# A change to a kernel

A Trainium2 kernel in raw Bass. Each change is traced through the code before it is run; then its result is given, and at the end why.

## The inputs

From the reference program:

~~~python
kernel_name = 'mk_sandwich_d1_jaxref_r4_a225a8'
_drawn_inputs = setup_inputs
def setup_inputs(seed: int=0):
    np.random.seed(seed)
    _w = jnp.asarray
    def _L0_attn_setup():
        import jax, jax.numpy as jnp
        import numpy as np
        import math
        B, N, D, H = (8, 1024, 256, 16)
        DH = D // H
        key = jax.random.key(seed)
        k1, k2, k3, k4 = jax.random.split(key, 4)
        s = 1.0 / math.sqrt(D)
        return {'x': jax.random.normal(k1, (B, N, D), dtype=jnp.float32), 'Wqk': jax.random.normal(k2, (D, D), dtype=jnp.float32) * s, 'Wv': jax.random.normal(k3, (D, D), dtype=jnp.float32) * s, 'Wo': jax.random.normal(k4, (D, D), dtype=jnp.float32) * s, 'tau': jnp.ones((H, 1, 1), dtype=jnp.float32)}
    _L0_attn_in = _L0_attn_setup()
    def _L0_ffn_setup():
        import jax, jax.numpy as jnp
        import numpy as np
        import math
        D_MODEL = 256
        D_FF = 1024
        NUM_EXPERTS = 8
        NUM_SHARED = 1
        E_ROUTED = NUM_EXPERTS - NUM_SHARED
        TOP_K = 2
        CAP_FACTOR = 1.25
        B, S = (4, 512)
        T = B * S
        CAPACITY = math.ceil(CAP_FACTOR * T * TOP_K / E_ROUTED)
        SHARED_SCALE = 1.0
        def _layernorm(x, g, b, eps=1e-05):
            mu = jnp.mean(x, axis=-1, keepdims=True)
            var = jnp.mean((x - mu) ** 2, axis=-1, keepdims=True)
            return (x - mu) * jax.lax.rsqrt(var + eps) * g + b
        key = jax.random.key(seed)
        ks = jax.random.split(key, 10)
        s = 0.02
        return {'x': jax.random.normal(ks[0], (B, S, D_MODEL), dtype=jnp.float32), 'ln_g': jnp.ones((D_MODEL,), jnp.float32), 'ln_b': jnp.zeros((D_MODEL,), jnp.float32), 'Wr': jax.random.normal(ks[1], (D_MODEL, E_ROUTED), jnp.float32) * s, 'W1': jax.random.normal(ks[2], (E_ROUTED, D_MODEL, D_FF), jnp.float32) * s, 'W3': jax.random.normal(ks[3], (E_ROUTED, D_MODEL, D_FF), jnp.float32) * s, 'W2': jax.random.normal(ks[4], (E_ROUTED, D_FF, D_MODEL), jnp.float32) * s, 'W1s': jax.random.normal(ks[5], (D_MODEL, D_FF), jnp.float32) * s, 'W3s': jax.random.normal(ks[6], (D_MODEL, D_FF), jnp.float32) * s, 'W2s': jax.random.normal(ks[7], (D_FF, D_MODEL), jnp.float32) * s}
    _L0_ffn_in = _L0_ffn_setup()
    _d = {'L0_attn_x': _L0_attn_in['x'], 'L0_attn_Wqk': _L0_attn_in['Wqk'], 'L0_attn_Wv': _L0_attn_in['Wv'], 'L0_attn_Wo': _L0_attn_in['Wo'], 'L0_attn_tau': _L0_attn_in['tau'], 'L0_ffn_ln_g': _L0_ffn_in['ln_g'], 'L0_ffn_ln_b': _L0_ffn_in['ln_b'], 'L0_ffn_Wr': _L0_ffn_in['Wr'], 'L0_ffn_W1': _L0_ffn_in['W1'], 'L0_ffn_W3': _L0_ffn_in['W3'], 'L0_ffn_W2': _L0_ffn_in['W2'], 'L0_ffn_W1s': _L0_ffn_in['W1s'], 'L0_ffn_W3s': _L0_ffn_in['W3s'], 'L0_ffn_W2s': _L0_ffn_in['W2s']}
    _x0 = _d['L0_attn_x']
    _d['L0_attn_x'] = jax.random.normal(jax.random.fold_in(jax.random.key(seed), 1), (4, 2048, 256), dtype=_x0.dtype)
    del _x0
    return _d
def setup_inputs(seed=0):
    import zlib
    import numpy as np
    out = dict(_drawn_inputs(seed))
    spreads = {'L0_attn_tau': (1.0, 0.2), 'L0_ffn_ln_g': (1.0, 0.2), 'L0_ffn_ln_b': (0.0, 0.1)}
    factors = {}
    for name, (base, spread) in spreads.items():
        noise = np.random.default_rng([zlib.crc32(name.encode()), seed]).standard_normal(out[name].shape)
        drawn = base * np.exp(spread * noise) if base else spread * noise
        out[name] = jnp.asarray(drawn.astype(out[name].dtype))
    for name, factor in factors.items():
        out[name] = (out[name] * factor).astype(out[name].dtype)
    return out
~~~

## The kernel

This version passes the check below. Parts that the changes do not touch are left out, as marked.

~~~python
from contextlib import ExitStack
import numpy as np
import concourse.bass as bass
from concourse import mybir
ALU = mybir.AluOpType
ACT = mybir.ActivationFunctionType
AX = mybir.AxisListType
F32 = mybir.dt.float32
F32R = mybir.dt.float32r
BF16 = mybir.dt.bfloat16
I32 = mybir.dt.int32
U32 = mybir.dt.uint32
P = 128
EPS = 1e-5
BIG = 3.0e38
OPEN = 4
TOP_K = 2
NOMINAL_TOKENS = 4 * 512
class Chain:
    def __init__(self, eng, sem, base):
        self.eng, self.sem, self.base, self.n = eng, sem, base, 0
    def step(self, ins):
        self.n += 1
        ins.then_inc(self.sem, 1)
    def settle(self):
        self.eng.wait_ge(self.sem, self.base + self.n)
    def link(self, ins):
        self.step(ins)
        self.settle()
def sandwich_kernel(nc, x_in, Wqk, Wv, Wo, tau, ln_g, ln_b, Wr, W1, W3, W2, W1s, W3s, W2s, x_turned, out):
    B, N, D = x_in.shape
    T = B * N
    H = tau.shape[0]
    DH = D // H
    KC = D // P
    HB = P // DH
# ... lines 37 to 41 left out
    GW = GT * P
    NT = T // P
    NG = T // GW
    GB = N // GW
# ... lines 46 to 51 left out
    UW = D + 2
# ... lines 53 to 73 left out
    with ExitStack() as ctx:
# ... lines 75 to 78 left out
        bank = [ctx.enter_context(nc.psum_tensor(f"bank{i}", [P, 512], F32)) for i in range(8)]
        ident = sb("ident", [P, P])
        ones = sb("ones", [P, P])
        zrow = sb("zrow", [P, D])
        onesb = sb("onesb", [P, P], BF16)
        earlier = sb("earlier", [P, P], BF16)
        identb = sb("identb", [P, P], BF16)
        headmask = sb("headmask", [P, HB, DH])
# ... lines 87 to 95 left out
        wqk = sb("wqk", [P, KC, D])
        wvo = sb("wvo", [P, 2, KC, D])
        wvT, wo = wvo[:, 0, :, :], wvo[:, 1, :, :]
# ... lines 99 to 115 left out
        own = sb("u", [P, GT * UW])
        hr = sb("hr", [P, KC, GW])
# ... lines 118 to 130 left out
        flat4 = lambda a: a.rearrange("p t d -> p (t d)")
# ... lines 132 to 136 left out
        nothing = sb("nothing", [P, 1])
# ... lines 138 to 164 left out
        rstd2 = sb("rstd2", [P, GT])
        veA = sb("veA", [P, GT])
        gs = flat4(ln_o[:, :, :]).rearrange("p (k j) -> p k j", k=KC)
# ... lines 168 to 173 stand in the diff
        m_lo = sb("m_lo", [P, KC, D], F32R)
        blank = early[:, 0:SPARE * UW]
        lgq = sb("lg", [P, 2 * GT, QUAD])
# ... lines 177 to 182 left out
        lost = sb("lost", [P, 2 * GT, 2, E])
        carry = sb("carry", [P, 2, E])
        pos = sb("pos", [P, 2 * GT, 2])
# ... lines 186 to 191 stand in the diff
        unfilled = once(lost)[:, 0:E * ST].rearrange("p (e s) -> p e s", s=ST)
        toblank = once(lost)[:, E * ST:2 * E * ST]
        gidx = sb("gidx", [P, E * ST], U32)
# ... lines 195 to 226 left out
        m_chain = sem("m_chain")
        m_pe = sem("m_pe")
        m_act = sem("m_act")
        m_dve = sem("m_dve")
# ... lines 231 to 252 left out
        lg_ps = sem("lg_ps")
# ... lines 254 to 271 left out
        h_out = sem("h_out")
# ... lines 273 to 302 left out
        t_half = sem("t_half")
        t_end = sem("t_end")
# ... lines 305 to 311 stand in the diff
                self.n, self.slot, self.wset, self.widths = n, slot, wset, widths
                self.landed, self.expert, self.w = landed, expert, sum(widths)
# ... lines 314 to 320 left out
        def shared_chunk(b, j, wide=False):
            c = Chunk(b * GB + j, (j + HELD) % 2, 0, [P] * GT, b * H_LOADS + 16 * j, PIECES, wide=wide)
# ... lines 323 to 330 left out
        def held_chunk(h):
            return Chunk(FIRST + 2 * E + h, h % 2, 0, [P] * GT, (B - 1) * H_LOADS + 16 * (GB - HELD + h),
# ... lines 333 to 368 left out
        def put(b, origin, q, names):
            for name, at in names:
# ... lines 371 to 384 stand in the diff
        R_NAMES = ("r_top", "r_next", "u_count", "u_slot", "u_place")
        def put_routing(b, origin, pairs, firsts, apart):
# ... lines 387 to 390 left out
        for name, places in X_FIRST_AT:
            for q, at in enumerate(places):
                put(0, -BEFORE, q, [(name, at)])
        put(0, -BEFORE, 0, zip(M_STEPS, M_FIRST_AT))
        put(0, -BEFORE, 0, [("scale_taus", 25)])
        for j, at in enumerate((17, 19, 19, 29, 33, 34)):
            put(0, -BEFORE, j, [("w_first", at)])
        for j, at in enumerate((19, 24, 24, 34, 38, 38)):
# ... lines 399 to 403 left out
        for q, places in enumerate(((-14, -13, -12, -12, -11, -10, -8, -7, -6, 1, 2),
# ... lines 405 to 410 left out
        X_AT, M_AT, MIX_AT = (None, 14, 72, 131), (None, 34, 93, 152), (None, 46, 107, 164)
# ... lines 412 to 438 left out
        def _(sp):
# ... lines 440 to 445 left out
            def load_piece(w, j, up, dn, stage):
# ... lines 447 to 449 left out
                if j < 4:
                    src = up[j // 2][(j % 2) * P:(j % 2 + 1) * P, :]
                    dst = stage[j % 3]
                else:
                    src = dn[j - 4]
                    dst = stage[j % 3]
                sp.dma_start(dst, src).then_inc(stage_in[j % 3], 16)
# ... lines 457 to 494 left out
            def store_h(b, q):
                if q > 0:
                    sp.wait_ge(hT_ok, OPEN + b * (2 * GB) + (2 * q + 2))
                    sp.sem_inc(sp_go, 1)
                    sp.dma_start(hT_d[b * GB + q], flat_h(hr)).then_inc(h_out, 16)
# ... lines 500 to 511 left out
            def load_h(b, j):
                n = b * GB + j
                sp.wait_ge(h_out, OPEN + b * H_LOADS + 16 * j)
# ... lines 515 to 517 left out
                if j == 1:
                    sp.wait_ge(lg_ps, OPEN + b * GB + 1)
# ... lines 520 to 526 left out
            def weight(dst, src, done):
                sp.dma_start(dst if dst is tsb else dst[:, :, :],
                             src.rearrange("(k p) n -> p k n", p=P)).then_inc(done, 16)
# ... lines 530 to 543 left out
            with nc.allow_non_contiguous_dma(reason="vectors of 256 values"):
                for dst, src in ((gcol, ln_g), (bcol, ln_b)):
                    sp.dma_start(dst[:, :], src.rearrange("(k p) -> p k", p=P)).then_inc(vec_in, 16)
                for h in range(HB):
                    src = tau.rearrange("(k h) a b -> (a b) h k", h=HB)[:, h, :]
                    sp.dma_start(taus[h * DH:(h + 1) * DH, :], src.broadcast_to([DH, KC])).then_inc(tau_in, 16)
# ... lines 550 to 600 left out
        def _(pool):
# ... lines 602 to 654 left out
            def u_send(t):
                def step(b, q):
                    if t == 0:
                        pool.wait_ge(r_slot, OPEN + b * 2 + (q // 2 + 1))
                        if q > 1:
                            pool.wait_ge(sent[q - 2], b * SENT + SENT)
                        else:
                            pool.wait_ge(sent[q + 2], b * SENT)
                        pool.sem_inc(pool_go, 1)
                    for c in range(2):
                        pool.indirect_dma_start(sent_d, bass.IndirectOffsetOnAxis(ap=sendto[:, q, t, c:c + 1], axis=0),
                                                u[q][:, t, :], None).then_inc(sent[q], 16)
# ... lines 667 to 747 left out
            def last_sum(g):
# ... lines 749 to 751 left out
                pool.indirect_dma_start(out_near, bass.IndirectOffsetOnAxis(ap=outidx[:, GROUP[g]:GROUP[g] + 1], axis=0),
                                        flat4(y), None, compute_op=ALU.add).then_inc(t_out[g % TY], 16)
# ... lines 754 to 767 left out
        def _(act_e):
            s = nc.scalar
            def x_high(b, q):
                act_e.wait_ge(xn_ok, OPEN + b * GB + (q + 1))
                act_e.wait_ge(g_done, OPEN + b * GB + q - 1)
                s.activation(xx[q % 2][:, :, 0, :], xnorm[q % 2][:, :, :], ACT.Copy).then_inc(xhi_ok, 1)
            def x_keep(b, q):
# ... lines 775 to 777 left out
                s.activation(xT_hi[:, :, cols], turned_at(b, q), ACT.Copy).then_inc(xthi_ok, 1)
            def m_step(dst, src, ready, count, func=ACT.Copy):
                def step(b, q):
                    act_e.wait_ge(ready, b * (MP if ready is m_pe else MD) + count)
                    s.activation(dst, src, func).then_inc(m_act, 1)
                return step
            def m_gram(b, q):
                act_e.wait_ge(g_done, OPEN + b * GB + GB)
                act_e.wait_ge(x2_ok, OPEN + b * GB)
                if b == 0:
                    s.activation(gf[:, 0, :], bank[4][:, 0:D], ACT.Copy).then_inc(m_act, 1)
# ... lines 789 to 798 stand in the diff
                for t in range(GT):
                    ins = s.activation(ln_o[:, t, :], bank[o_bank(b, q) + t // 2][:, (t % 2) * D:(t % 2 + 1) * D],
# ... lines 801 to 804 left out
            def u_keep(k):
                def step(b, q):
                    if opens(b, q) and k == 1:
                        return
                    act_e.wait_ge(ut_ps, OPEN + b * (2 * GB) + (2 * q + k + 1))
                    act_e.wait_ge(lg_ps, OPEN + b * GB + q)
                    if b == 0 and q == 0:
                        act_e.wait_ge(vec_in, 48)
                    if q == 0:
                        act_e.wait_ge(hlo_ok, b * GB)
                    else:
                        act_e.wait_ge(h_out, OPEN + b * H_LOADS + 16 * (q - 1))
                    if opens(b, q):
                        s.activation(h_hi[:, shared_chunk(0, 0).slot, 0, :], bank[6][:, :], ACT.Identity,
                                     scale=gcol[:, 0:1], bias=bcol[:, 0:1]).then_inc(first_hi, 1)
# ... lines 820 to 831 stand in the diff
                    act_e.wait_ge(ht_ps, OPEN + c.x * 2 + (k + 1))
                    act_e.wait_ge(hlo_ok, c.n)
                    s.activation(hfull[:, k, 0:c.w], bank[7][:, 0:c.w], ACT.Identity,
                                 scale=gcol[:, k:k + 1], bias=bcol[:, k:k + 1]).then_inc(hf_ok, 1)
                if k == KC - 1:
# ... lines 837 to 844 left out
                    s.activation(chunk_h(h_hi, c), chunk_from(c), ACT.Copy).then_inc(hhi_ok, 1)
            def high_piece(w, j, wset, stage):
# ... lines 847 to 852 left out
                hi, lo, src = piece(j, wset, stage)
                act_e.wait_ge(stage_in[j % 3], w * 32 + 16 * (j // 3 + 1))
                s.activation(hi, src, ACT.Copy).then_inc(w_hi, 1)
            def high(c, m):
                act_e.wait_ge(act_ok, OPEN + c.n * FM + (m + 1))
                act_e.wait_ge(dn_done, OPEN + c.n * FM + (m - 3))
                s.activation(act_hi[:, m % 4, 0:c.w], act[:, m % 2, 0:c.w], ACT.Copy).then_inc(ahi_ok, 1)
# ... lines 860 to 894 left out
            s.activation(wvT[:, :, :].rearrange("p k d -> p (k d)"), bank[6][:, :], ACT.Copy).then_inc(wvT_ok, 1)
            steps["w_first"] = lambda b, j: high_piece(0, j, 0, stage_first)
            def h_first(b, q):
                slot = shared_chunk(0, 0).slot
                act_e.wait_ge(hT_ok, OPEN + 2)
                s.activation(h_hi[:, slot, 1, :], hfull[:, 1, :], ACT.Copy).then_inc(hhi_ok, 1)
# ... lines 901 to 940 left out
        def _(pe):
            t_ = nc.tensor
# ... lines 943 to 946 left out
            def x_gram(b, q):
# ... lines 948 to 953 left out
                for t in range(GT):
                    for k in range(KC):
# ... lines 956 to 959 left out
                        ins = t_.matmul(bank[4 + k][:, o:c], a[:, k * P:(k + 1) * P], a[:, o:c],
                                        start=(q == 0 and t == 0), stop=(q == GB - 1 and t == GT - 1))
                ins.then_inc(g_done, 1)
            def m_turn(b, q):
                pe.wait_ge(m_act, OPEN + b * MA + 1)
                if b == 0:
                    pe.wait_ge(wvT_ok, 1)
                else:
                    pe.wait_ge(r_read, OPEN + b * 2)
                    for k, c in ((0, 0), (0, 1), (1, 1)):
                        t_.transpose(bank[6][:, k * D + c * P:k * D + (c + 1) * P], gs[:, c, D + k * P:D + (k + 1) * P],
# ... lines 971 to 977 stand in the diff
                if b == 0:
                    pe.wait_ge(const_in, 32)
                    pe.wait_ge(m_chain, 1)
                else:
                    pe.wait_ge(m_dve, b * MD + 1)
                for c in (1, 0):
# ... lines 984 to 1019 stand in the diff
                elif q > 1:
                    pe.wait_ge(lno_ok, OPEN + (1 if q == 2 else 3))
                for t in range(GT):
# ... lines 1023 to 1028 stand in the diff
                        ins.then_inc(o_half, 1)
                ins.then_inc(o_ok, 1)
            def first_turn(k):
                if k == 0:
                    pe.wait_ge(u_half, 1)
                    for c in range(KC):
                        for t in range(GT // 2):
                            t_.transpose(bank[6 + c][:, t * P:(t + 1) * P], u[0][:, t, c * P:(c + 1) * P], ident[:, :])
                    pe.wait_ge(u_ok, OPEN + 1)
                for t in range(GT // 2, GT):
                    ins = t_.transpose(bank[6 + k][:, t * P:(t + 1) * P], u[0][:, t, k * P:(k + 1) * P], ident[:, :])
                ins.then_inc(ut_ps, 1)
            def u_turn(k):
                def step(b, q):
                    if opens(b, q):
                        first_turn(k)
                        return
                    if k == 0:
                        pe.wait_ge(u_ok, OPEN + b * GB + (q + 1))
                        pe.wait_ge(hT_ok, OPEN + b * (2 * GB) + 2 * q)
                        if q == GB - 1:
                            pe.wait_ge(r_read, OPEN + b * 2 + 1)
                    else:
                        pe.wait_ge(lg_ok, OPEN + b * GB + q)
                    for t in range(GT):
                        ins = t_.transpose(bank[6 + k][:, t * P:(t + 1) * P], u[q][:, t, k * P:(k + 1) * P], ident[:, :])
                    ins.then_inc(ut_ps, 1)
                return step
            def u_route(b, q):
# ... lines 1058 to 1067 left out
                ins.then_inc(lg_ps, 1)
# ... lines 1069 to 1094 left out
            def turn(c, k):
# ... lines 1096 to 1137 left out
            def body(prev, c, nxt, between=lambda place: None):
                first_wide = c.wide and prev is not None and not prev.wide
                for m in range(FM):
                    up(c, m, first_wide)
                    between(2 * m)
                    if m in (4, 5) and nxt is not None and nxt.expert is not None:
                        turn(nxt, m - 4)
# ... lines 1145 to 1155 left out
            for k in range(KC):
                for c in range(KC):
                    ins = t_.matmul(bank[6][:, k * D:(k + 1) * D], tsb[:, c, k * P:(k + 1) * P], center[:, c, :],
                                    start=(c == 0), stop=(c == KC - 1))
            ins.then_inc(wvT_ps, 1)
            def keep_clock(step, n):
                def paced(b, q):
                    step(b, q)
                    for _ in range(n.get((b, q), 0)):
# ... lines 1165 to 1172 stand in the diff
                attend(opening_steps, place)
            for prev, c, nxt in first_chunks():
                body(prev, c, nxt, lambda place: attend(steps, 2 * FM * c.n + place))
# ... lines 1176 to 1193 left out
        def _(dve):
# ... lines 1195 to 1207 left out
            def x_stats(b, q):
# ... lines 1209 to 1212 left out
                ch = Chain(dve, a_chain, (b * GB + q) * 2)
                x = x_from(b, q)
                stats(ch, lambda t: x[:, t, :], stX[:, q % 2, :, :], mvX[:, q % 2, :, :])
                v.tensor_scalar(veX[:, q, :], mvX[:, q % 2, :, 1], EPS, None, ALU.add).then_inc(a_var, 1)
            def x_norm(b, q):
# ... lines 1218 to 1224 left out
                for t in range(GT):
                    ins = v.tensor_scalar(xnorm[q % 2][:, t, :], x_from(b, q)[:, t, :], mvX[:, q % 2, t, 0:1],
                                          rstdX[:, q % 2, t:t + 1],
                                          ALU.subtract, ALU.mult)
                ins.then_inc(xn_ok, 1)
            def x_low(b, q):
                cols = slice(q * GW, (q + 1) * GW)
# ... lines 1232 to 1239 stand in the diff
                if b == 0:
                    dve.wait_ge(g_done, OPEN + GB)
                    ch.step(v.tensor_copy(gf[:, 1, P:D], bank[5][:, P:D]))
                    return
                dve.wait_ge(m_act, OPEN + b * MA + 1)
                dve.wait_ge(sent[0], b * SENT)
                dve.wait_ge(ut_ps, OPEN + b * (2 * GB))
                v.tensor_tensor(gf[:, 1, P:D], gs[:, 1, P:D], gs[:, 1, D + P:2 * D], ALU.add)
                v.tensor_copy(gf[:, 1, 0:P], gs[:, 1, D:D + P])
                ch.step(v.tensor_tensor(gf[:, 0, :], gs[:, 0, 0:D], gs[:, 0, D:2 * D], ALU.add))
            def m_sym(b, q):
                dve.wait_ge(m_chain, b * M_STEPS + 1)
                dve.wait_ge(m_pe, b * MP + 1)
                if b == 0:
# ... lines 1254 to 1273 stand in the diff
                ch.link(ins)
                ch.link(v.tensor_reduce(small[:, 1, :], lc[:, :, :], AX.X, ALU.max))
                for k in range(KC):
                    ins = v.tensor_scalar(lc[:, k, :], lc[:, k, :], small[:, 1, k:k + 1], None, ALU.subtract)
                ins.then_inc(m_dve, 1)
            def m_softmax(b, q):
                ch = Chain(dve, m_chain, b * M_STEPS + M_AT["softmax"])
                dve.wait_ge(m_act, OPEN + b * MA + 4)
# ... lines 1282 to 1299 stand in the diff
                    if opens(b, q) and t == 0:
                        dve.wait_ge(o_half, 1)
# ... lines 1302 to 1304 left out
                v.scalar_tensor_tensor(out=veB[:, :], in0=veX[:, q, :], scalar=EPS, in1=mvB[:, :, 1],
                                       op0=ALU.mult, op1=ALU.add).then_inc(b_var, 1)
            def o_norm(b, q):
                dve.wait_ge(b_rstd, b * GB + (q + 1))
                v.scalar_tensor_tensor(out=nbiasB[:, :], in0=mvB[:, :, 0], scalar=-1.0, in1=rstdB[:, :],
                                       op0=ALU.mult, op1=ALU.mult).then_inc(b_nb, 1)
            def x_part(b, q):
                dve.wait_ge(xhi_ok, OPEN + (b - 1) * GB + (q + 1))
                v.tensor_tensor(xx[q % 2][:, :, 1, :], xnorm[q % 2][:, :, :], xx[q % 2][:, :, 0, :].bitcast(F32),
                                ALU.subtract).then_inc(xlo_ok, 1)
            def add_half(h):
                dve.wait_ge((lno_half, lno_ok)[h], (1, OPEN + 1)[h])
                cut = slice(2 * h, 2 * h + 2)
                v.tensor_tensor(x2[:, 0, cut, :], ln_o[:, cut, :], x2[:, 0, cut, :], ALU.add).then_inc((x2_half, x2_ok)[h], 1)
                dve.wait_ge((x2_half, x2_ok)[h], (1, OPEN + 1)[h])
            def o_add(b, q):
# ... lines 1321 to 1325 left out
                v.tensor_tensor(x2[:, q % 2, :, :], ln_o[:, :, :], x2[:, q % 2, :, :], ALU.add).then_inc(x2_ok, 1)
            def u_stats(b, q):
# ... lines 1328 to 1332 left out
                v.tensor_scalar(ve2[:, :], mv2[:, :, 1], 1.0 + EPS, EPS * EPS, ALU.mult, ALU.add).then_inc(b_var2, 1)
            def u_norm(b, q):
# ... lines 1335 to 1341 left out
                elif q == 0:
                    dve.wait_ge(m_pe, MP)
# ... lines 1344 to 1353 left out
            def first_keep(b, q):
                if opens(b, q):
                    dve.wait_ge(ut_ps, OPEN + 2)
                    dve.wait_ge(vec_in, 48)
                    v.tensor_scalar(hfull[:, 1, :], bank[7][:, :], gcol[:, 1:2], bcol[:, 1:2],
                                    ALU.mult, ALU.add).then_inc(hT_ok, 1)
            R_STEPS, S_STEPS = 9, 8
            def u_copy(b, q):
                g = b * GB + q
                dve.wait_ge(lg_ps, OPEN + g + 1)
# ... lines 1364 to 1373 left out
            def r_top(b, pair):
# ... lines 1375 to 1377 left out
                v.scalar_tensor_tensor(out=lg, in0=oh[:, :, 0, :], scalar=-BIG, in1=lg,
                                       op0=ALU.mult, op1=ALU.add).then_inc(r_top_ok, 1)
# ... lines 1380 to 1386 left out
            def u_slot(b, pair):
# ... lines 1388 to 1390 left out
                ch.link(v.tensor_tensor(place_of[:, :, :, :], counts[pair].rearrange("p (t c e) -> p t c e", c=2, e=E), over_t,
                                        ALU.add))
                ch.link(v.tensor_tensor(carry[:, :, :], carry[:, :, :], totals[pair].rearrange("p (c e) -> p c e", e=E),
                                        ALU.add))
                dve.sem_inc(r_read, 1)
            def u_place(b, pair):
                ch = Chain(dve, s_chain, (b * 2 + pair) * S_STEPS + 2)
                by_tile = lambda a: a.rearrange("p t c e -> p (t c) e")
                ch.link(v.scalar_tensor_tensor(out=by_tile(lost[:, :, :, :]), in0=by_tile(place_of[:, :, :, :]),
                                               scalar=float(ROOM),
                                               in1=lostid[:, :, :].rearrange("p g (t b) -> p (g t) b", b=1
                                                                             ).broadcast_to([P, 2 * GT * 2, E]),
                                               op0=ALU.is_ge, op1=ALU.mult))
                ch.link(v.scalar_tensor_tensor(out=place_of[:, :, :, :], in0=place_of[:, :, :, :], scalar=float(ROOM - 1),
                                               in1=base[:, :, :].rearrange("p (a c) e -> p a c e", a=1
                                                                           ).broadcast_to([P, 2 * GT, 2, E]),
                                               op0=ALU.min, op1=ALU.add))
                ch.link(v.tensor_tensor(place_of[:, :, :, :], place_of[:, :, :, :], lost[:, :, :, :], ALU.max))
                ch.link(v.tensor_tensor(place_of[:, :, :, :], place_of[:, :, :, :], oh[:, :, :, :], ALU.mult))
                ch.link(v.tensor_reduce(pos[:, :, :], place_of[:, :, :, :], AX.X, ALU.add))
                ch.step(v.tensor_copy(sendto[:, 2 * pair:2 * pair + 2, :, :].rearrange("p q t c -> p (q t) c"),
                                      pos[:, :, :]))
# ... lines 1413 to 1419 stand in the diff
            def low_piece(w, j, wset, stage):
                hi, lo, src = piece(j, wset, stage)
                dve.wait_ge(w_hi, w * PIECES + (j + 1))
                v.tensor_tensor(lo, src, hi.bitcast(F32), ALU.subtract).then_inc(w_lo, 1)
            def prep(c):
# ... lines 1425 to 1433 left out
                v.tensor_tensor(chunk_h(h_lo, c), chunk_from(c), chunk_h(h_hi, c).bitcast(F32),
                                ALU.subtract).then_inc(hlo_ok, 1)
            def low(c, m):
                dve.wait_ge(ahi_ok, c.n * FM + (m + 1))
                dve.wait_ge(dn_done, OPEN + c.n * FM + (m - 3))
                v.tensor_tensor(act_lo[:, m % 4, 0:c.w], act[:, m % 2, 0:c.w],
                                act_hi[:, m % 4, 0:c.w].bitcast(F32), ALU.subtract).then_inc(alo_ok, 1)
            def gates(c):
# ... lines 1442 to 1448 left out
                ch.link(v.reciprocal(grec[:, :], gsum[:, :]))
                ch.link(v.scalar_tensor_tensor(out=gdif[:, :], in0=ex, scalar=1.0, in1=second[:, :, :].rearrange("p e s -> p (e s)")[:, cols],
                                               op0=ALU.subtract, op1=ALU.mult))
                v.scalar_tensor_tensor(out=gate[:, par, c.slot, :], in0=gdif[:, :], scalar=1.0, in1=grec[:, :],
                                       op0=ALU.add, op1=ALU.mult).then_inc(e_gate, 1)
            def body(prev, c, nxt, between=lambda place: None):
                for m in range(FM):
# ... lines 1456 to 1459 left out
                    v.tensor_tensor(act[:, m % 2, 0:c.w], bank[(4 if c.wide and m % 2 else 0) + 1][:, 0:c.w],
                                    act[:, m % 2, 0:c.w], ALU.mult).then_inc(act_ok, 1)
# ... lines 1462 to 1467 left out
                        prep(nxt)
                    between(2 * m + 1)
# ... lines 1470 to 1475 stand in the diff
            def h_first(b, q):
                slot = shared_chunk(0, 0).slot
                dve.wait_ge(hT_ok, OPEN + 2)
                for k, (ready, done) in enumerate(((first_hi, first_lo), (hhi_ok, hlo_ok))):
                    dve.wait_ge(ready, 1)
                    v.tensor_tensor(h_lo[:, slot, k, :], hfull[:, k, :], h_hi[:, slot, k, :].bitcast(F32),
                                    ALU.subtract).then_inc(done, 1)
# ... lines 1483 to 1486 left out
            def indices(b, q):
                ch = Chain(dve, i_chain, 0)
                over_s = lambda a: a.rearrange("p (e a) -> p e a", a=1).broadcast_to([P, E, ST])
                flat = lambda a: a.rearrange("p e s -> p (e s)")
                slots = slot[:, :].rearrange("p (a s) -> p a s", a=1).broadcast_to([P, E, ST])
                ch.step(v.tensor_scalar(shift[:, :], carry[:, 0, :], -1.0, float(E * ROOM), ALU.mult, ALU.add))
                ch.step(v.tensor_tensor(filled[:, :], carry[:, 0, :], carry[:, 1, :], ALU.add))
                ch.link(v.tensor_tensor(second[:, :, :], slots, over_s(carry[:, 0, :]), ALU.is_ge))
                ch.step(v.tensor_tensor(unfilled, slots, over_s(filled[:, :]), ALU.is_ge))
                ch.link(v.tensor_tensor(moved, second[:, :, :], over_s(shift[:, :]), ALU.mult))
# ... lines 1497 to 1512 left out
            v.tensor_scalar(outidx[:, :], tokid[:, :].rearrange("p (g t) -> p g t", t=GT)[:, :, 0], 1.0 / GT, None,
                            ALU.mult).then_inc(t_idx, 1)
            def last_half(g, h):
                dve.wait_ge((dn_half, dn_done)[h], (1, OPEN + NCH * FM)[h])
                half = flat4(last_y[g % TY][:, 2 * h:2 * h + 2, :])
                v.tensor_tensor(half, half, bank[2 + h][:, :], ALU.add).then_inc(t_sum, 1)
                dve.wait_ge(t_sum, HELD + h)
            def last_stats(g):
# ... lines 1521 to 1524 left out
                elif GROUP[g] == FIRST:
                    dve.wait_ge(y_sb, OPEN + NCH - HELD + 1)
                    v.tensor_tensor(flat4(y), flat4(y), flat4(ysb[:, 0, :, :]), ALU.add).then_inc(t_sum, 1)
# ... lines 1528 to 1530 left out
            def last_moments(g):
# ... lines 1532 to 1542 left out
                v.tensor_scalar(t_ve[g % SLOTS], mvg[:, :, 1], EPS, None, ALU.add).then_inc(t_var, 1)
            def last_bias(g):
                dve.wait_ge(t_rstd, g + 1)
                v.scalar_tensor_tensor(out=t_bias[g % SLOTS], in0=t_mv[g % SLOTS][:, :, 0], scalar=-1.0, in1=t_scale[g % SLOTS],
                                       op0=ALU.mult, op1=ALU.mult).then_inc(t_nb, 1)
# ... lines 1548 to 1570 left out
            for h in (1, 0):
                dve.wait_ge((t_act, t_sum)[h], (NG, HELD + 2)[h])
                half = slice(2 * h, 2 * h + 2)
                v.tensor_tensor(flat4(close_x[:, half, :]), flat4(close_x[:, half, :]), flat4(y[:, half, :]),
                                ALU.add).then_inc(t_half, 1)
# ... lines 1576 to 1603 left out
~~~

## The check

Each version is built for the chip and then run in the instruction-level simulator with its race detector on. The run must end, and the outputs must be finite and agree with the reference within bounds. A version can fail by a data race, a semaphore race, a deadlock, NaN or inf, wrong values, a read of memory that it has not written, or a refusal by the build. The simulator fills memory that was never written with NaN and refuses most reads of bytes that still belong to an earlier tile.

## Change 1, to the kernel above

~~~diff
--- before.py
+++ after.py
@@ -168,6 +168,7 @@
         gf, tsb = by_tile(own[:, 0:KC * D]), by_tile(own[:, KC * D:2 * KC * D])
         sS = hr[:, 0, 0:KC * P].rearrange("p (k j) -> p k j", k=KC)
         sD = hr[:, 0, KC * P:2 * KC * P].rearrange("p (k j) -> p k j", k=KC)
+        sQ = hr[:, 1, 0:KC * DH]
         lc = sb("lc", [P, KC, DH])
         small = sb("small", [P, 8, KC])
         m_hi = sb("m_hi", [P, KC, D], F32R)
@@ -186,6 +187,7 @@
         sendto = sb("sendto", [P, GB, GT, 2], U32)
         shift = sb("shift", [P, E])
         second = sb("second", [P, E, ST])
+        own16 = second[:, :, :].rearrange("p e s -> p (e s)")[:, 0:DH]
         filled = sb("filled", [P, E])
         once = lambda a: a[:, :, :, :].rearrange("p t c e -> p (t c e)")
         moved = once(place_of)[:, 0:E * ST].rearrange("p (e s) -> p e s", s=ST)
@@ -305,7 +307,7 @@
         t_out = [sem(f"t_out{i}") for i in range(TY)]
         NCONST = 24
         H_LOADS = 16 * (GB - 1)
-        MA, MP, MD = 6, 6, 5
+        MA, MP, MD, MC = 8, 9, 6, 8
         PIECES = 6
         class Chunk:
             def __init__(self, n, slot, wset, widths, landed, opening, expert=None, wide=False):
@@ -371,14 +373,14 @@
                 schedule[BEFORE + origin + at].append((name, b, q))
         X_STEPS = (("x_stats", 0), ("x_norm", 3), ("x_high", 4), ("x_part", 5), ("x_gram", 7))
         T_STEPS = (("x_turned", (13, 16, 18, 20)), ("x_keep", (16, 18, 21, 23)), ("x_low", (17, 19, 22, 24)))
-        M_STEPS = ("m_gram", "m_turn", "m_cross", "m_sym", "m_times_wqk", "m_keep_t", "m_dots", "m_keep_s", "m_diag", "m_rowdiag",
+        M_STEPS = ("m_gram", "m_turn", "m_cross", "m_sym", "m_times_wqk", "m_keep_t", "m_dots", "m_pick", "m_rowdiag",
                    "m_logits", "m_exp", "m_softmax", "m_times_wo", "m_keep_n", "m_times_wv", "m_high", "m_low")
         X_FIRST_AT = (("x_stats", (8, 9, 11, 13)), ("x_norm", (10, 12, 14, 15)), ("x_gram", (10, 12, 14, 15)),
                       ("x_turned", (14, 14, 14, 15)), ("x_keep", (16, 18, 24, 26)), ("x_low", (19, 20, 34, 34)))
-        M_FIRST_AT = (20, 22, 22, 23, 24, 25, 26, 27, 28, 30, 31, 32, 33, 34, 35, 36, 36, 37)
-        M_AT_PLACES = (None, (0, 1, 2, 2, 3, 3, 4, 4, 5, 6, 6, 7, 8, 9, 9, 10, 10, 11),
-                       (0, 1, 2, 2, 3, 3, 4, 4, 5, 6, 6, 9, 10, 11, 11, 12, 12, 13),
-                       (0, 1, 2, 2, 3, 3, 4, 4, 5, 6, 6, 7, 8, 9, 9, 10, 10, 11))
+        M_FIRST_AT = (20, 22, 22, 23, 24, 25, 26, 28, 30, 31, 32, 33, 34, 35, 36, 36, 37)
+        M_AT_PLACES = (None, (0, 1, 2, 2, 3, 3, 4, 5, 6, 6, 7, 8, 9, 9, 10, 10, 11),
+                       (0, 1, 2, 2, 3, 3, 4, 5, 6, 6, 9, 10, 11, 11, 12, 12, 13),
+                       (0, 1, 2, 2, 3, 3, 4, 5, 6, 6, 7, 8, 9, 9, 10, 10, 11))
         O_STEPS = (("o_mix", 0), ("o_stats", 1), ("o_norm", 3), ("o_apply", 3), ("o_add", 5), ("u_stats", 7),
                    ("u_norm", 9), ("u_turn0", 11), ("u_turn1", 12), ("u_route", 14), ("u_copy", 15))
         O_NAMES = [name for name, _ in O_STEPS]
@@ -789,10 +791,12 @@
                     return
                 s.activation(gs[:, 0, :], bank[4][:, :], ACT.Copy)
                 s.activation(gs[:, 1, P:2 * D], bank[5][:, P:2 * D], ACT.Copy).then_inc(m_act, 1)
-            def keep_s(b, q):
-                act_e.wait_ge(lg_ps, OPEN + b * GB)
-                act_e.wait_ge(h_out, OPEN + b * H_LOADS)
-                m_step(hr[:, 0, 0:KC * P], bank[6][:, 0:KC * P], m_pe, 3)(b, q)
+            def m_halves(dst, banks, ready, order):
+                def step(b, q):
+                    for n, k in enumerate(order):
+                        act_e.wait_ge(m_pe, b * MP + ready + n)
+                        s.activation(dst[:, k, :], bank[banks[k]][:, 0:D], ACT.Copy).then_inc(m_act, 1)
+                return step
             def o_apply(b, q):
                 act_e.wait_ge(b_nb, b * GB + (q + 1))
                 act_e.wait_ge(x2_ok, OPEN + b * GB + q)
@@ -820,12 +824,11 @@
                     s.activation((hfull if q == 0 else hr)[:, k, :], bank[6 + k][:, :], ACT.Identity,
                                  scale=gcol[:, k:k + 1], bias=bcol[:, k:k + 1]).then_inc(hT_ok, 1)
                 return step
-            tflat = flat4(tsb)
             steps = {"x_high": x_high, "x_keep": x_keep, "m_gram": m_gram,
-                     "m_keep_t": m_step(tflat, bank[4][:, :], m_pe, 2), "m_keep_s": keep_s,
+                     "m_keep_t": m_halves(tsb, (5, 4), 2, (1, 0)),
                      "m_exp": m_step(lc[:, :, :], lc[:, :, :], m_dve, 3, ACT.Exp),
-                     "m_keep_n": m_step(tflat, bank[6][:, :], m_pe, 5),
-                     "m_high": m_step(m_hi[:, :, :].rearrange("p k d -> p (k d)"), bank[4][:, :], m_pe, 6),
+                     "m_keep_n": m_halves(tsb, (6, 5), 6, (0, 1)),
+                     "m_high": m_halves(m_hi, (4, 5), 8, (0, 1)),
                      "o_apply": o_apply, "u_turn0": u_keep(0), "u_turn1": u_keep(1)}
             def prep(c, k):
                 if c.expert is not None:
@@ -971,7 +974,7 @@
                                      ident[:, :])
             def m_cross(b, q):
                 if b > 0:
-                    pe.wait_ge(m_chain, b * 9 + 1)
+                    pe.wait_ge(m_chain, b * MC + 1)
                 o = 0 if b == 0 else D
                 t_.transpose(bank[6][:, o:o + P], gf[:, 0, P:D], ident[:, :]).then_inc(m_pe, 1)
             def m_times_wqk(b, q):
@@ -984,36 +987,36 @@
                     if b == 0 and c == 0:
                         pe.wait_ge(m_dve, 1)
                     for k in range(KC):
-                        ins = t_.matmul(bank[4][:, c * D:(c + 1) * D], gf[:, k, c * P:(c + 1) * P], wqk[:, k, :],
+                        ins = t_.matmul(bank[5 - c][:, 0:D], gf[:, k, c * P:(c + 1) * P], wqk[:, k, :],
                                         start=(k == 0), stop=(k == KC - 1))
-                ins.then_inc(m_pe, 1)
+                    ins.then_inc(m_pe, 1)
             def m_dots(b, q):
-                pe.wait_ge(m_act, OPEN + b * MA + 2)
-                for c in range(KC):
-                    for k in range(KC):
+                for n, k in enumerate((1, 0)):
+                    pe.wait_ge(m_act, OPEN + b * MA + 2 + n)
+                    for c in range(KC):
                         ins = t_.matmul(bank[6][:, c * P:(c + 1) * P], wqk[:, k, c * P:(c + 1) * P],
-                                        tsb[:, k, c * P:(c + 1) * P], start=(k == 0), stop=(k == KC - 1))
+                                        tsb[:, k, c * P:(c + 1) * P], start=(k == 1 and c == 0), stop=(k == 0),
+                                        skip_group_check=True)
                 ins.then_inc(m_pe, 1)
             def m_rowdiag(b, q):
                 pe.wait_ge(m_dve, b * MD + 2)
-                t_.matmul(bank[5][:, 0:KC * P], ones[:, :], hr[:, 0, KC * P:2 * KC * P],
+                t_.matmul(bank[5][:, 0:KC * DH], headmask[:, :, :].rearrange("p h e -> p (h e)"), sQ,
                           start=True, stop=True).then_inc(m_pe, 1)
             def m_times_wo(b, q):
                 pe.wait_ge(m_dve, b * MD + 4)
                 for c in range(KC):
-                    ins = t_.matmul(bank[6][:, c * D:(c + 1) * D], sD[:, c, :], wo[:, c, :], start=True, stop=True)
-                ins.then_inc(m_pe, 1)
+                    t_.matmul(bank[6 - c][:, 0:D], sD[:, c, :], wo[:, c, :], start=True,
+                              stop=True).then_inc(m_pe, 1)
             def m_times_wv(b, q):
-                pe.wait_ge(m_act, OPEN + b * MA + 5)
                 pe.wait_ge(wvT_ok, 1)
                 for c in range(KC):
                     for k in range(KC):
-                        ins = t_.matmul(bank[4][:, c * D:(c + 1) * D], wvT[:, k, c * P:(c + 1) * P], tsb[:, k, :],
+                        if c == 0:
+                            pe.wait_ge(m_act, OPEN + b * MA + 5 + k)
+                        ins = t_.matmul(bank[4 + c][:, 0:D], wvT[:, k, c * P:(c + 1) * P], tsb[:, k, :],
                                         start=(k == 0), stop=(k == KC - 1))
-                ins.then_inc(m_pe, 1)
+                    ins.then_inc(m_pe, 1)
             def o_mix(b, q):
-                if q == 0:
-                    pe.wait_ge(m_dve, b * MD + MD)
                 pe.wait_ge(xtlo_ok, b * GB + (q + 1))
                 if not (isinstance(b, int) and b == 0):
                     pe.wait_ge(lno_ok, OPEN + b * GB + q)
@@ -1023,6 +1026,8 @@
                     o = bank[o_bank(b, q) + t // 2][:, (t % 2) * D:(t % 2 + 1) * D]
                     cols = slice(q * GW + t * P, q * GW + (t + 1) * P)
                     for k in range(KC):
+                        if q == 0 and t == 0:
+                            pe.wait_ge(m_dve, b * MD + 5 + k)
                         ins = three(o, xT_hi[:, k, cols], xT_lo[:, k, cols], m_hi[:, k, :], m_lo[:, k, :],
                                     k == 0, k == KC - 1)
                     if opens(b, q) and t == 1:
@@ -1165,8 +1170,8 @@
                         t_.matmul(bank[0][:, 0:P], onesb[:, :], onesb[:, :], start=True, stop=True)
                 return paced
             opening_steps = dict(steps)
-            for name, n in (("m_times_wqk", {(0, 0): 5}), ("m_dots", {(0, 0): 10}), ("m_rowdiag", {(0, 0): 60}),
-                            ("m_times_wo", {(0, 0): 5}), ("m_times_wv", {(0, 0): 12}), ("o_mix", {(0, 1): 25, (0, 2): 35}),
+            for name, n in (("m_times_wqk", {(0, 0): 3}), ("m_dots", {(0, 0): 18}), ("m_rowdiag", {(0, 0): 40}),
+                            ("m_times_wo", {(0, 0): 3}), ("m_times_wv", {(0, 0): 6}), ("o_mix", {(0, 1): 25, (0, 2): 35}),
                             ("u_turn1", {(0, 0): 36})):
                 opening_steps[name] = keep_clock(steps[name], n)
             for place in range(-BEFORE, 0):
@@ -1232,8 +1237,8 @@
                 dve.wait_ge(xthi_ok, b * GB + (q + 1))
                 v.tensor_tensor(xT_lo[:, :, cols], turned_at(b, q), xT_hi[:, :, cols].bitcast(F32),
                                 ALU.subtract).then_inc(xtlo_ok, 1)
-            M_AT = {"turn": 0, "logits": 1, "softmax": 6}
-            M_STEPS = 9
+            M_AT = {"turn": 0, "pick": 1, "logits": 3, "softmax": 6}
+            M_STEPS = MC
             gflat = flat4(gf)
             def m_sum(b, q):
                 ch = Chain(dve, m_chain, b * M_STEPS + M_AT["turn"])
@@ -1254,20 +1259,26 @@
                     v.tensor_copy(gf[:, 1, 0:P], bank[6][:, 0:P]).then_inc(m_dve, 1)
                     return
                 v.tensor_tensor(gflat, gflat, bank[6][:, :], ALU.add).then_inc(m_dve, 1)
-            def m_diag(b, q):
-                dve.wait_ge(m_act, OPEN + b * MA + 3)
-                v.tensor_tensor(sD, sS, ident[:, :].rearrange("p (a j) -> p a j", a=1).broadcast_to([P, KC, P]),
+            def m_pick(b, q):
+                ch = Chain(dve, m_chain, b * M_STEPS + M_AT["pick"])
+                dve.wait_ge(lg_ps, OPEN + b * GB)
+                dve.wait_ge(h_out, OPEN + b * H_LOADS)
+                dve.wait_ge(m_pe, b * MP + 4)
+                hm = headmask[:, :, :].rearrange("p h e -> p (h e)").rearrange("p (a j) -> p a j", a=1)
+                ch.link(v.tensor_tensor(sS, bank[6][:, 0:KC * P].rearrange("p (k j) -> p k j", k=KC),
+                                        hm.broadcast_to([P, KC, P]), ALU.mult))
+                ch.link(v.tensor_reduce(lc[:, :, :], sS.rearrange("p k (h e) -> p k e h", e=DH), AX.X, ALU.add))
+                diag = sQ.rearrange("p (k e) -> p k e", e=DH)
+                v.tensor_tensor(diag, lc[:, :, :], own16.rearrange("p (a e) -> p a e", a=1).broadcast_to([P, KC, DH]),
                                 ALU.mult).then_inc(m_dve, 1)
                 dve.wait_ge(m_dve, b * MD + 2)
-                v.tensor_reduce(small[:, 0, :], sD, AX.X, ALU.add)
+                v.tensor_reduce(small[:, 0, :], diag, AX.X, ALU.add)
             def m_logits(b, q):
                 ch = Chain(dve, m_chain, b * M_STEPS + M_AT["logits"])
-                dve.wait_ge(m_pe, b * MP + 4)
-                ch.link(v.scalar_tensor_tensor(out=hr[:, 0, 0:KC * P], in0=hr[:, 0, 0:KC * P], scalar=2.0,
-                                               in1=bank[5][:, 0:KC * P], op0=ALU.mult, op1=ALU.subtract))
-                hm = headmask[:, :, :].rearrange("p h e -> p (h e)").rearrange("p (a j) -> p a j", a=1)
-                ch.link(v.tensor_tensor(sS, sS, hm.broadcast_to([P, KC, P]), ALU.mult))
-                ch.link(v.tensor_reduce(lc[:, :, :], sS.rearrange("p k (h e) -> p k e h", e=DH), AX.X, ALU.add))
+                dve.wait_ge(m_pe, b * MP + 5)
+                ch.link(v.scalar_tensor_tensor(out=lc[:, :, :].rearrange("p k e -> p (k e)"),
+                                               in0=lc[:, :, :].rearrange("p k e -> p (k e)"), scalar=2.0,
+                                               in1=bank[5][:, 0:KC * DH], op0=ALU.mult, op1=ALU.subtract))
                 for k in range(KC):
                     ins = v.tensor_scalar(lc[:, k, :], lc[:, k, :], small[:, 0, k:k + 1], taus[:, k:k + 1],
                                           ALU.subtract, ALU.mult)
@@ -1282,18 +1293,16 @@
                 ch.link(v.tensor_reduce(small[:, 2, :], lc[:, :, :], AX.X, ALU.add))
                 ch.link(v.reciprocal(small[:, 3, :], small[:, 2, :]))
                 for k in range(KC):
-                    ins = v.tensor_scalar(lc[:, k, :], lc[:, k, :], small[:, 3, k:k + 1], None, ALU.mult)
-                ch.link(ins)
-                for k in range(KC):
                     own = lc[:, k, :].rearrange("p (a e) -> p a e", a=1).broadcast_to([P, HB, DH])
-                    ins = v.tensor_tensor(sD[:, k, :].rearrange("p (h e) -> p h e", e=DH), headmask[:, :, :],
-                                          own, ALU.mult)
+                    ins = v.scalar_tensor_tensor(out=sD[:, k, :].rearrange("p (h e) -> p h e", e=DH), in0=own,
+                                                 scalar=small[:, 3, k:k + 1], in1=headmask[:, :, :],
+                                                 op0=ALU.mult, op1=ALU.mult)
                 ins.then_inc(m_dve, 1)
             def m_low(b, q):
-                flat = lambda t: t.rearrange("p k d -> p (k d)")
-                dve.wait_ge(m_act, OPEN + b * MA + 6)
-                v.tensor_tensor(flat(m_lo[:, :, :]), bank[4][:, :], flat(m_hi[:, :, :]).bitcast(F32),
-                                ALU.subtract).then_inc(m_dve, 1)
+                for k in range(KC):
+                    dve.wait_ge(m_act, OPEN + b * MA + 7 + k)
+                    v.tensor_tensor(m_lo[:, k, :], bank[4 + k][:, 0:D], m_hi[:, k, :].bitcast(F32),
+                                    ALU.subtract).then_inc(m_dve, 1)
             def o_stats(b, q):
                 ch = Chain(dve, b_chain, (b * GB + q) * 2)
                 def half(t):
@@ -1413,7 +1422,7 @@
                 ch.settle()
                 dve.sem_inc(r_slot, 1)
             steps = {"x_stats": x_stats, "x_norm": x_norm, "x_part": x_part, "x_low": x_low, "o_add": o_add,
-                     "m_turn": m_sum, "m_sym": m_sym, "m_diag": m_diag, "m_logits": m_logits,
+                     "m_turn": m_sum, "m_sym": m_sym, "m_pick": m_pick, "m_logits": m_logits,
                      "m_softmax": m_softmax, "m_low": m_low, "o_stats": o_stats, "o_norm": o_norm,
                      "u_stats": u_stats, "u_norm": u_norm, "u_turn1": first_keep, "u_copy": u_copy, "r_top": r_top, "r_next": r_next,
                      "u_slot": u_slot, "u_place": u_place}
@@ -1470,6 +1479,7 @@
             def scale_taus(b, q):
                 dve.wait_ge(const_ok, NCONST)
                 dve.wait_ge(tau_in, 16 * HB)
+                v.tensor_reduce(own16, ident[:, :].rearrange("p (h e) -> p e h", e=DH), AX.X, ALU.add)
                 v.tensor_scalar(taus[:, :], taus[:, :], 1.0 / SQ, None, ALU.mult).then_inc(tau_ok, 1)
                 dve.wait_ge(tau_ok, 1)
             steps["scale_taus"] = scale_taus
~~~

### Trace

1. Hunks in order.
 - `sQ` is `hr[:, 1, 0:32]`, and `own16` is the first 16 floats of `second`.
 - `MA, MP, MD, MC = 8, 9, 6, 8`.
 - `m_keep_s` and `m_diag` give way to `m_pick`; the place tables are shortened.
 - ACT: `m_halves` copies one bank per half for `m_keep_t` (5,4), `m_keep_n` (6,5) and `m_high` (4,5).
 - PE: `m_times_wqk` uses banks 5 and 4. `m_dots` has k outermost with one start. `m_rowdiag` uses `headmask` and `sQ` into bank 5. `m_times_wo` uses banks 6 and 5, and `m_times_wv` banks 4 and 5. `o_mix` waits per k.
 - Dummy matmul counts into bank 0 change.
 - DVE: `m_pick`, shorter `m_logits`, fused `m_softmax`, split `m_low`, and `own16` filled in `scale_taus`.

2. Tables. `M_STEPS` now holds gram, turn, cross, sym, times_wqk, keep_t, dots, pick, rowdiag, logits, exp, softmax, times_wo, keep_n, times_wv, high, low: 17 names. `M_FIRST_AT` has 20,22,22,23,24,25,26,28,30,31,32,33,34,35,36,36,37: 17. Each row of `M_AT_PLACES` also has 17. Nothing shifts under `zip`.

3. `m_act` per batch: gram 1, keep_t 2 and 3, exp 4, keep_n 5 and 6, high 7 and 8, so `MA` = 8. Waits: `m_dots` 2+n gives 2,3; `m_softmax` 4; `m_times_wv` 5+k gives 5,6; `m_low` 7+k gives 7,8. For b=1 the base is OPEN+8, and `m_turn` waits for OPEN+9, the second gram. All agree.

4. `m_pe`: cross 1, times_wqk 2 and 3 (the increment moved inside the c loop), dots 4, rowdiag 5, times_wo 6 and 7, times_wv 8 and 9. `MP` = 9. Waits: sym 1, keep_t 2,3, pick 4, logits 5, keep_n 6,7, high 8,9. `u_norm`'s printed `dve.wait_ge(m_pe, MP)` becomes 9, the last one. Agreed.

5. `m_dve`: sym 1, pick 2, logits 3, softmax 4, low 5 and 6; `MD` = 6. Waits: rowdiag 2, exp 3, times_wo 4, o_mix 5+k. `m_chain`: turn 1, pick 2,3, logits 4,5,6 (combination, scaled pair, maximum), softmax 7,8. The bases 0, 1, 3, 6 and `MC` = 8 match. The removed link in softmax and the two removed in logits are accounted for. For b=3, `m_cross` waits for 25, the first step after 24. `m_pe`, `m_dve` and `m_chain` each have one incrementing engine, so no wait on them is met by mixed sources.

6. Is the T product put in the right halves? c=1 writes `bank[4]` and c=0 writes `bank[5]`. `m_halves(tsb, (5, 4), 2, (1, 0))` takes k=1 from bank 4 at count 2, then k=0 from bank 5 at count 3. Right. Can the bank 5 write meet a read of the gram? At b=0 DVE copies `bank[5][:, P:D]` with the chain step, and PE waits `m_chain` 1. ACT's read of bank 4 precedes it through `m_act` 1. At b>0 ACT reads both before its `m_act` increment, which `m_turn` awaited. Ordered.

7. `m_dots` accumulates two column groups of bank 6 at once. Sequence: k=1,c=0 start; k=1,c=1 no start; k=0,c=0; k=0,c=1. The Trainium skill's PSUM page says a `first_mm` clears the bits of the whole bank in the written quadrants, and a matmul without it overwrites where the bit is clear. So columns 128:256 are overwritten at k=1 and added to at k=0; columns 0:128 stay set from the first. The groups use disjoint columns, which is the idiom allowed there. A start on each c would have cleared nothing needed only if the groups were sequential; here there is only one. Values are right. The earlier contents of bank 6 were read by `m_sym`, covered by `m_dve` 1 waited in `m_times_wqk`.

8. `m_pick` algebra. S masked by `headmask`, summed over h, gives `lc[p,k,e]` = S[p, 16·head(p)+e]. `own16[p,e]` = sum over h of ident[p,16h+e], which is 1 exactly for e = p mod 16. Hence `diag[p,k,e]` holds the diagonal at its own e, and its row sum is S[p,p], as `small[:, 0, :]` held before. `m_rowdiag`: out[p,(k,e)] = sum over j of headmask[j,p]·diag[j,k,e], which is S at j = 16·head(p)+e, given the symmetric block mask. Then 2·lc − that − small equals the old expression after masking. Shapes: lhsT [128,128], rhs [128,32], output 32 columns. Correct.

9. Hazards in `m_pick`. It reads `bank[6]` after `m_pe` 4, one PSUM input only. `hr` is overwritten: the waits on `lg_ps` and `h_out` moved with it from `keep_s`. They cover PE's reads and the three stores of the previous batch, for `hr[:, 1]` as well. Is either wait cyclic? The stores depend on steps of the previous batch, issued before this place; the old ACT wait stood one place earlier. PE's read of `sQ` follows `m_dve` 2.

10. `small[:, 0, :]` is produced by an unsignalled reduce, then read in `m_logits`. Between them stands `ch.link(v.scalar_tensor_tensor(...))`, a later DVE instruction that completes and is waited on. The Trainium skill's Vector page says one intervening DVE op or a semaphore removes the stale read. The in-place `lc` update follows the `m_dve` 2 wait, so the diag read is over.

11. `own16`: who writes it and who overwrites it? `scale_taus` at place 25 reduces `ident` after `const_ok`, followed by the taus op and the wait on `tau_ok`; `m_pick` is first at 28. `second` is rewritten only in `indices` among the printed lines, whose chain base 0 marks a single run on `carry` after routing. Where `ident` is built is left out; `const_ok` at the full `NCONST` is the printed evidence. Whether other left-out lines touch `second` is not shown.

12. `m_softmax` writes `sD` with in0 = broadcast `lc`, a [P,1] scalar, in1 = `headmask`: all SBUF at partition 0, the same product as before. The reciprocal is linked before it.

13. `m_times_wo`: c=0 to bank 6, whose S was read in the first linked op of `m_pick`; c=1 to bank 5, whose row sums were read in the first link of `m_logits`. `m_dve` 4 covers both. `m_halves(tsb, (6, 5), 6, (0, 1))` reads them in matching order. `tsb` was last read by `m_dots`, before count 6.

14. `m_times_wv`: c=0,k=0 waits 5, k=1 waits 6. Bank 4 was emptied at `m_act` 2. Bank 5 is written only at c=1, after count 6, when ACT has left it. `m_high` reads bank 4 while PE writes bank 5: different banks. `m_low` k reads after ACT's own copy of that bank.

15. `o_mix` may start after `m_dve` 5 while ACT or DVE still reads bank 5. Does it write there? t=0 writes `bank[o_bank(b, q) + 0]`; `o_bank` is left out. With base 4, bank 4 is already released at 5, and bank 5 is first written at t=2, after wait 6. With base 6, bank 6 was emptied by keep_n. For k=1 the wait for 6 precedes the first reads of `m_hi[:, 1]` and `m_lo[:, 1]`, so the operands are covered.

16. The riskiest new access is the early `o_mix` write beside the bank 5 readers, closed by `pe.wait_ge(m_dve, b * MD + 5 + k)` before t=1 and t=2. Next is `own16` inside `second`, closed by the single late `indices`. All counters balance and the algebra is preserved. The remaining risk is in left-out lines (`tflat`, `o_bank`, other users of `second`). The forecast is a pass.

Verdict before the run: it passes the check (chance of passing: 87 in 100).

### Result

The version passed the check. It also gave the right result on a Trainium2 chip.

## Why change 1 passed

A near version failed with a data race:

~~~text
PsumBankConflict: PSUM bank conflict (core 0): Activation READ(bank4) and the earlier PE WRITE(bank4) both use PSUM bank 4, partitions 0-31, and nothing orders them: the earlier instruction is PE instruction #41 and engine Activation is only synchronized with PE instructions through #39.
Prior Instruction I-3836 :  PE Matmult out=[dt.float32@bank4_set:[[512, 128], [1, 256]]] in=[dt.float32@sb_wqk_set+256:[[512, 128], [1, 256]], dt.float32@sb_u_set+256:[[1032, 128], [1, 128]]] start_tensor_calc=False stop_tensor_calc=True tile_size=(128, 128) tile_position=(0, 0)  update:S[m_pe]++1
[cut]
~~~

From that version to this one:

~~~diff
--- before.py
+++ after.py
@@ -792,9 +792,9 @@
                 s.activation(gs[:, 0, :], bank[4][:, :], ACT.Copy)
                 s.activation(gs[:, 1, P:2 * D], bank[5][:, P:2 * D], ACT.Copy).then_inc(m_act, 1)
-            def m_halves(dst, src, ready, order):
+            def m_halves(dst, banks, ready, order):
                 def step(b, q):
                     for n, k in enumerate(order):
                         act_e.wait_ge(m_pe, b * MP + ready + n)
-                        s.activation(dst[:, k, :], src[:, k * D:(k + 1) * D], ACT.Copy).then_inc(m_act, 1)
+                        s.activation(dst[:, k, :], bank[banks[k]][:, 0:D], ACT.Copy).then_inc(m_act, 1)
                 return step
             def o_apply(b, q):
@@ -826,8 +826,8 @@
                 return step
             steps = {"x_high": x_high, "x_keep": x_keep, "m_gram": m_gram,
-                     "m_keep_t": m_halves(tsb, bank[4], 2, (1, 0)),
+                     "m_keep_t": m_halves(tsb, (5, 4), 2, (1, 0)),
                      "m_exp": m_step(lc[:, :, :], lc[:, :, :], m_dve, 3, ACT.Exp),
-                     "m_keep_n": m_halves(tsb, bank[6], 6, (0, 1)),
-                     "m_high": m_halves(m_hi, bank[4], 8, (0, 1)),
+                     "m_keep_n": m_halves(tsb, (6, 5), 6, (0, 1)),
+                     "m_high": m_halves(m_hi, (4, 5), 8, (0, 1)),
                      "o_apply": o_apply, "u_turn0": u_keep(0), "u_turn1": u_keep(1)}
             def prep(c, k):
@@ -988,5 +988,5 @@
                         pe.wait_ge(m_dve, 1)
                     for k in range(KC):
-                        ins = t_.matmul(bank[4][:, c * D:(c + 1) * D], gf[:, k, c * P:(c + 1) * P], wqk[:, k, :],
+                        ins = t_.matmul(bank[5 - c][:, 0:D], gf[:, k, c * P:(c + 1) * P], wqk[:, k, :],
                                         start=(k == 0), stop=(k == KC - 1))
                     ins.then_inc(m_pe, 1)
@@ -1006,5 +1006,5 @@
                 pe.wait_ge(m_dve, b * MD + 4)
                 for c in range(KC):
-                    t_.matmul(bank[6][:, c * D:(c + 1) * D], sD[:, c, :], wo[:, c, :], start=True,
+                    t_.matmul(bank[6 - c][:, 0:D], sD[:, c, :], wo[:, c, :], start=True,
                               stop=True).then_inc(m_pe, 1)
             def m_times_wv(b, q):
@@ -1014,5 +1014,5 @@
                         if c == 0:
                             pe.wait_ge(m_act, OPEN + b * MA + 5 + k)
-                        ins = t_.matmul(bank[4][:, c * D:(c + 1) * D], wvT[:, k, c * P:(c + 1) * P], tsb[:, k, :],
+                        ins = t_.matmul(bank[4 + c][:, 0:D], wvT[:, k, c * P:(c + 1) * P], tsb[:, k, :],
                                         start=(k == 0), stop=(k == KC - 1))
                     ins.then_inc(m_pe, 1)
@@ -1302,5 +1302,5 @@
                 for k in range(KC):
                     dve.wait_ge(m_act, OPEN + b * MA + 7 + k)
-                    v.tensor_tensor(m_lo[:, k, :], bank[4][:, k * D:(k + 1) * D], m_hi[:, k, :].bitcast(F32),
+                    v.tensor_tensor(m_lo[:, k, :], bank[4 + k][:, 0:D], m_hi[:, k, :].bitcast(F32),
                                     ALU.subtract).then_inc(m_dve, 1)
             def o_stats(b, q):
~~~

The change lets ACT copy one half of a product while PE still computes the other. `m_times_wqk` now increments `m_pe` after each c, and `m_halves` waits only for `ready + n`. At count 2 ACT copies the c=1 half, while nothing orders that copy against the c=0 matmuls.

The line that keeps this legal is `bank[5 - c][:, 0:D]`, read through `bank[banks[k]]` with `(5, 4)`: c=1 is in bank 4 and c=0 in bank 5.

The near version put both halves in `bank[4]`. The matmul its message names writes 256 columns from the bank's start with `wqk` at +256 and `stop_tensor_calc=True`, so it is c=0, k=1. The ACT read is not printed; it is likely the copy of columns 256 to 511, which are disjoint bytes of the same bank.

The deciding rule is in the Trainium skill's PSUM page and in the message: two engines must be ordered per bank and quadrant, not per address. `bank[6 - c]` and `bank[4 + c]` apply the same cure to the other two products, and `m_low` follows with `bank[4 + k]`. The message shows only the first product; conflicts in the other two in the near version are not run. The passing version also ran correctly on the chip.

The trace in hindsight. The forecast was right. Step 14 comes closest to the deciding fact, with "different banks" for `m_high` beside the second half of `m_times_wv`; steps 6 and 13 match the halves to their banks and order them against older readers, but never say that ACT's copy overlaps PE's next half. Step 16 ranked the early `o_mix` first, although the near version broke in `m_times_wqk`. Step 15 rested on the left-out `o_bank`, step 11 on unseen users of `second` and the left-out build of `ident`. The pass settles those doubts for the simulator, and the correct chip result agrees.

To carry over. When one completion signal for a PSUM product is split into one per half, so that another engine can drain the first half during the second, check that the halves lie in different banks; disjoint columns of one bank still conflict.
